# A change to a kernel

A Trainium2 kernel in raw Bass. Each change is traced through the code before it is run; then its result is given, and at the end why.

## The inputs

From the reference program:

~~~python
kernel_name = 'mk_sandwich_d1_jaxref_r4_3dfba7'
~~~

The reference program's inputs, by name, type and shape:

~~~text
L0_attn_hidden_states: float32 [16, 512, 512]
L0_attn_Wq_down: float32 [384, 512]
L0_attn_Wq_up: float32 [512, 384]
L0_attn_Wkv_down: float32 [128, 512]
L0_attn_k_up: float32 [16, 128, 32]
L0_attn_v_up: float32 [16, 128, 32]
L0_attn_Wo: float32 [512, 512]
L0_ffn_gate_up_packed: int32 [2816, 64]
L0_ffn_gate_up_scales: float16 [4, 2816]
L0_ffn_down_packed: int32 [512, 176]
L0_ffn_down_scales: float16 [11, 512]
~~~

## The kernel

This version passes the check below. Parts that the changes do not touch are left out, as marked.

~~~python
from contextlib import ExitStack
import concourse.bass as bass
import numpy as np
from concourse import mybir
B, L, D = 16, 512, 512
H, HD = 16, 32
RQ, RKV = 384, 128
I = 1408
P = 128
NT = L // P
KC = D // P
HG = P // HD
NG = H // HG
MI = I // P
GROUPS = D // P
UNITS = 2 * MI + MI
S_X, S_W, S_WQ, S_W4 = 2.0 ** 4, 2.0 ** 8, 2.0 ** 6, 2.0 ** 6
S_C, S_QK, S_V, S_H = 2.0 ** 4, 2.0 ** 4, 2.0 ** 6, 2.0 ** -8
S_SCORE = S_QK * S_QK
ROW_MAX = 1024.0
FP8_SCALE = 2.0 ** 6
EPS, RMS_EPS = 1e-5, 1e-6
COUNTS = {
    "dense": (0, 14, 44, 44), "freev": (0, 9, 31, 31), "freea": (0, 5, 13, 13), "spare": (0, 4, 8, 8),
    "sparefree": (0, 4, 8, 8), "hi": (0, 13, 17, 17),
    "mx": (0, 64, 64, 64), "mxfree": (0, 64, 64, 64), "mh": (0, 1, 1, 1), "mrow": (0, 16, 16, 16),
    "st": (0, 64, 64, 64), "exp": (0, 64, 64, 64), "pv": (0, 4, 4, 4), "sumc": (0, 4, 4, 4), "oc": (0, 4, 4, 4),
    "on": (0, 4, 4, 4), "oh": (0, 4, 4, 4), "ol": (0, 4, 4, 4), "stk": (0, 384, 384, 384), "xin": (16, 16, 16, 0),
    "xres": (64, 0, 64, 64), "ln1": (4, 4, 4, 0), "ve": (1, 1, 7, 6), "rs": (1, 1, 7, 6),
    "z2": (0, 0, 4, 4), "add2": (0, 0, 4, 4), "ln3": (0, 0, 4, 4), "yn": (0, 0, 4, 4),
    "po": (0, 0, 4, 4), "out0": (16, 0, 32, 32), "out1": (16, 0, 32, 32), "tanh": (0, 0, 11, 11), "hh": (0, 0, 11, 11),
    "hl": (0, 0, 11, 11), "chain": (8, 12, 44, 36),
}
F_EARLY = 7
ATT_JOBS = {"C": 0, "Q": 1, "K": 5, "V": 9, "MT": 13}
BOTH_JOBS = {"WO": 0, "C": 4, "Q": 5, "K": 9, "V": 13, "F": 17, "MT": 17 + 2 * F_EARLY + 1, "F2": 17 + 2 * F_EARLY + 2,
             "D": 18 + 2 * MI}
FFN_JOBS = {"WO": 0, "F": 4, "D": 4 + 2 * MI}
TAKES = {"WO": "a", "C": "v", "Q": "v", "K": "v", "V": "a", "F": "v", "MT": "a", "F2": "v", "D": "a"}
SLOTS = 2 * H
GU_PRODUCTS = 3 * KC
D_PRODUCTS = 3 * MI
D_FIRST = 18
D_TAIL = 12
LN1_SLOT = 13
LATE = MI - F_EARLY - 1
SLOT_WEIGHTS = (9, 7, 5, 4)
def mx_cut(slot):
    n = 2 * F_EARLY * GU_PRODUCTS - GU_PRODUCTS
    return GU_PRODUCTS + n * slot // SLOTS
def mx_done(q):
    return next((s for s in range(SLOTS) if mx_cut(s + 1) >= GU_PRODUCTS * (q + 1)), SLOTS) if q else -1
def exp_cut(slot):
    n = 2 * LATE * GU_PRODUCTS + NT * D_PRODUCTS - D_TAIL
    weight = [SLOT_WEIGHTS[s // 2 % NT] for s in range(SLOTS)]
    return n * sum(weight[:slot]) // sum(weight)
def exp_done(products):
    return next((s for s in range(SLOTS) if exp_cut(s + 1) >= products), SLOTS)
def late_done(m, up):
    return exp_done(GU_PRODUCTS * (2 * (m - F_EARLY - 1) + up + 1))
def down_done(i):
    n = 2 * LATE * GU_PRODUCTS
    return exp_done(n + (D_PRODUCTS + D_FIRST, 2 * D_PRODUCTS, 3 * D_PRODUCTS, 4 * D_PRODUCTS)[i])
def layer_program(nc, x, wq_down, wq_up_t, wkv_down_t, k_up_t, v_up_t, wo_t, gu_packed, gu_scales,
# ... lines 65 to 67 left out
    ACT, ALU = mybir.ActivationFunctionType, mybir.AluOpType
    ctx = ExitStack()
    with ctx:
        def sb(name, shape, dt):
            return ctx.enter_context(nc.sbuf_tensor(name, shape, dt))
# ... lines 73 to 79 left out
        xin = sb("xin", [P, NT, D], f32)
# ... lines 81 to 86 left out
        qst = sb("qst", [P, H, L], f16)
        kst = sb("kst", [P, H, L], f16)
# ... lines 89 to 92 left out
        arena = sb("arena", [P, X20 + 2 * KC * L // 2], f32)
# ... lines 94 to 96 left out
        qk = arena[:, HT0:HT0 + 4 * NG * L // 2].bitcast(f16).rearrange("p (s a b) -> p s a b", s=4, a=NG)
# ... lines 98 to 100 left out
        xn2 = arena[:, O0:X20].rearrange("p (a b) -> p a b", a=NT)
        x2t = arena[:, X20:X20 + KC * L].bitcast(f16).rearrange("p (s a b) -> p s a b", s=2, a=KC)
        GUW, DNW = 2 * MI * (D // 8), KC * (I // 8)
        W = GUW + DNW
# ... lines 105 to 123 left out
        id32 = sb("id32", [P, P], f32)
# ... lines 125 to 135 left out
        def ps(name):
            return ctx.enter_context(nc.psum_tensor(name, [P, 512], f32))
        dense = [ps(f"dense{i}") for i in range(4)]
        score = [ps(f"score{i}") for i in range(2)]
        psO, psSum = ps("psO"), ps("psSum")
        spare = [score[0], score[1], psO, psSum]
        sem = {n: ctx.enter_context(nc.semaphore("s_" + n)) for n in COUNTS}
        s_w = ctx.enter_context(nc.semaphore("s_w"))
        s_w4 = ctx.enter_context(nc.semaphore("s_w4"))
        s_const = ctx.enter_context(nc.semaphore("s_const"))
        s_aug = ctx.enter_context(nc.semaphore("s_aug"))
        s_passed_v = ctx.enter_context(nc.semaphore("s_passed_v"))
        s_passed_t = ctx.enter_context(nc.semaphore("s_passed_t"))
        s_mask = ctx.enter_context(nc.semaphore("s_mask"))
        s_ones = ctx.enter_context(nc.semaphore("s_ones"))
        s_half = ctx.enter_context(nc.semaphore("s_half"))
        s_bits = ctx.enter_context(nc.semaphore("s_bits"))
        s_prep_mm = ctx.enter_context(nc.semaphore("s_prep_mm"))
        s_prep_hi = ctx.enter_context(nc.semaphore("s_prep_hi"))
        s_prep_lo = ctx.enter_context(nc.semaphore("s_prep_lo"))
        s_raw_hi = ctx.enter_context(nc.semaphore("s_raw_hi"))
        s_raw_lo = ctx.enter_context(nc.semaphore("s_raw_lo"))
        s_blk_a = ctx.enter_context(nc.semaphore("s_blk_a"))
        s_blk_v = ctx.enter_context(nc.semaphore("s_blk_v"))
        def val(name, t, k):
            pre, n0, nb, n_last = COUNTS[name]
            if isinstance(t, int) and t == 0:
                return pre + k
            if isinstance(t, int) and t == B:
                return pre + n0 + nb * (B - 2) + n_last + k
            return nb * t + (pre + n0 - nb + k)
        def jobs(t):
            if isinstance(t, int) and t == 0:
                return ATT_JOBS
            return FFN_JOBS if isinstance(t, int) and t == B else BOTH_JOBS
        def job_f(t, m, up):
            q, j = 2 * m + up, jobs(t)
            return j["F2"] + q - 2 * F_EARLY - 1 if "F2" in j and q > 2 * F_EARLY else j["F"] + q
        def taken(eng, t, n):
            j = jobs(t)
            kind_of = lambda n: max((k for k in j if j[k] <= n), key=lambda k: j[k])
            who = TAKES[kind_of(n)] if n >= 0 else "a"
            count = sum(1 for i in range(n + 1) if TAKES[kind_of(i)] == who) if n >= 0 else n + 1
            eng.wait_ge(sem["free" + who], val("free" + who, t, count))
        def bank(t, n):
            pre, n0, nb, n_last = COUNTS["dense"]
            start = 0 if isinstance(t, int) and t == 0 else n0
            return (start + n) % 4
        def terms(w, a, n):
            out_ = []
            for c in range(n):
                out_ += [(w(0, c), a(0, c)), (w(0, c), a(1, c)), (w(1, c), a(0, c))]
            return out_
        def block_of(u, g):
            if u < 2 * MI:
                w0, k = (D // 8) * u + 16 * g, GROUPS * u + g
            else:
                m = u - 2 * MI
                w0, k = GUW + (I // 8) * g + 16 * m, 2 * MI * GROUPS + MI * g + m
            return codes8[:, :, 4 * w0:4 * w0 + 64], k
        def unit_dst(u, s):
            if u < 2 * MI:
                return wgu[:, s, :, P * u:P * u + P]
            return wdn[:, s, u - 2 * MI, :].rearrange("p (a b) -> p a b", a=4)
        block = ctx.enter_context(nc.Block())
        @block.tensor
        def _(pe):
            def open_job(t, n):
                if isinstance(t, int) and t == 0 and n < 4:
                    return
                taken(pe, t, n - 4)
            def products(dst, tt, first=True, last=True):
                for k, (w, a) in enumerate(tt):
                    ins = nc.tensor.matmul(dst, w, a, start=first and k == 0, stop=last and k == len(tt) - 1)
                return ins
            def transposes(c, src):
                for i in range(NT):
                    ins = nc.tensor.transpose(spare[c][:, P * i:P * i + P], src(i), id32[:, :])
                ins.then_inc(sem["spare"], 1)
            def prepare():
                pe.wait_ge(s_const, 64)
                pe.wait_ge(s_ones, 1)
                pe.wait_ge(s_w, 96)
                for c in range(KC):
                    for r in range(3):
                        ins = nc.tensor.matmul(dense[c][:, :], raw_wqd[:, r, P * c:P * c + P], raw_wqu[:, r, :],
                                               start=r == 0, stop=r == 2)
                    ins.then_inc(s_prep_mm, 1)
                for u in range(UNITS):
                    pe.wait_ge(s_prep_lo, u + 1)
                    pe.wait_ge(s_blk_v if u % 2 else s_blk_a, 4 * (u // 2) + 4)
                    for g in range(4):
                        ins = nc.tensor.transpose(dense[u % 4][:, P * g:P * g + P], wblk[:, u % 4, g, :], id32[:, :])
                    ins.then_inc(s_prep_mm, 1)
                pe.wait_ge(s_prep_lo, KC + UNITS)
                pe.wait_ge(s_raw_lo, 4)
            def step(t, att, ffn, nxt):
                j = jobs(t)
                if att:
                    pe.wait_ge(sem["ln1"], val("ln1", t, 0) if not (isinstance(t, int) and t == 0) else 4)
                    for c in range(KC):
                        if c == 2 and ffn:
                            pe.wait_ge(sem["oc"], val("oc", t, 0))
                        transposes(c, lambda i: xin[:, i, P * c:P * c + P])
                if ffn:
                    for part, (lo, hi) in enumerate(((0, 3 * (NG - 1)), (3 * (NG - 1), 3 * NG))):
                        pe.wait_ge(sem["ol"], val("ol", t, part - 1))
                        for i in range(NT):
                            n = j["WO"] + i
                            if part == 0:
                                open_job(t, n)
                            tt = terms(lambda s, c: ot[:, s, c, P * i:P * i + P], lambda s, c: wo[:, s, c, :], NG)
                            ins = products(dense[bank(t, n)][:, :], tt[lo:hi], part == 0, part == 1)
                            if part == 1:
                                ins.then_inc(sem["dense"], 1)
                if att:
                    pe.wait_ge(sem["sparefree"], val("sparefree", t, 4))
                    open_job(t, j["C"])
                    products(dense[bank(t, j["C"])][:, :],
                             terms(lambda s, c: wkv[:, s, c, :], lambda s, c: xt[:, s, c, :], KC)
                             ).then_inc(sem["dense"], 1)
                    for g in range(NG):
                        open_job(t, j["Q"] + g)
                        products(dense[bank(t, j["Q"] + g)][:, :],
                                 terms(lambda s, c: wq[:, s, c, P * g:P * g + P], lambda s, c: xt[:, s, c, :], KC)
                                 ).then_inc(sem["dense"], 1)
                    taken(pe, t, j["C"])
                    for g in range(NG):
                        open_job(t, j["K"] + g)
                        products(dense[bank(t, j["K"] + g)][:, :],
                                 terms(lambda s, c: kup[:, s, P * g:P * g + P], lambda s, c: ct[:, s, :], 1)
                                 ).then_inc(sem["dense"], 1)
                    for i in range(NT):
                        open_job(t, j["V"] + i)
                        products(dense[bank(t, j["V"] + i)][:, :],
                                 terms(lambda s, c: ct[:, s, P * i:P * i + P], lambda s, c: vup[:, s, :], 1)
                                 ).then_inc(sem["dense"], 1)
                if ffn:
                    pe.wait_ge(sem["ln3"], val("ln3", t, 4))
                    for c in range(KC):
                        transposes(c, lambda i: xn2[:, i, P * c:P * c + P])
                    pe.wait_ge(sem["sparefree"], val("sparefree", t, 8 if att else 4))
                def ffn_up(m, up, a, b):
                    n = job_f(t, m, up)
                    if a == 0:
                        open_job(t, n)
                    col = I * up + P * m
                    tt = terms(lambda s, c: wgu[:, s, c, col:col + P], lambda s, c: x2t[:, s, c, :], KC)
                    ins = products(dense[bank(t, n)][:, :], tt[a:b], a == 0, b == 12)
                    if b == 12:
                        ins.then_inc(sem["dense"], 1)
                def ffn_down(i, a, b):
                    n = j["D"] + i
                    if a == 0:
                        open_job(t, n)
                    tt = terms(lambda s, m: ht[:, s, m, P * i:P * i + P], lambda s, m: wdn[:, s, m, :], MI)
                    pe.wait_ge(sem["hl"], val("hl", t, (b + 2) // 3))
                    ins = products(dense[bank(t, n)][:, :], tt[a:b], a == 0, b == D_PRODUCTS)
                    if b == D_PRODUCTS:
                        ins.then_inc(sem["dense"], 1)
                def run_early(a, b):
                    for q in range(2 * F_EARLY):
                        lo, hi = max(a, GU_PRODUCTS * q), min(b, GU_PRODUCTS * (q + 1))
                        if lo < hi:
                            ffn_up(q // 2, q % 2, lo - GU_PRODUCTS * q, hi - GU_PRODUCTS * q)
# ... lines 301 to 312 left out
                        start += last - first
                if not att:
                    for m in range(MI):
                        ffn_up(m, 0, 0, 12)
                        ffn_up(m, 1, 0, 12)
                    for i in range(NT):
                        ffn_down(i, 0, D_PRODUCTS)
                    return
                if ffn:
                    run_early(0, mx_cut(0))
                if isinstance(t, int) and t == 0:
                    pe.wait_ge(s_aug, 32)
                pe.wait_ge(sem["stk"], val("stk", t, 384))
                for h in range(H):
                    for i in range(NT):
                        k = NT * h + i
                        if k >= 2:
                            pe.wait_ge(sem["mxfree"], val("mxfree", t, k - 1))
                        nc.tensor.matmul(score[k % 2][:, 0:P * (i + 1)], qst[0:P - 1, h, P * i:P * i + P],
                                         kst[0:P - 1, h, 0:P * (i + 1)], start=True, stop=True).then_inc(sem["mx"], 1)
                        if ffn and i % 2 == 1:
                            run_early(mx_cut(k // 2), mx_cut(k // 2 + 1))
                if ffn:
                    ffn_up(F_EARLY, 0, 0, GU_PRODUCTS)
                pe.wait_ge(sem["mh"], val("mh", t, 1))
                open_job(t, j["MT"])
                pe.sem_inc(s_passed_t, 1)
                nc.tensor.transpose(dense[bank(t, j["MT"])][0:H * NT, 0:P // 2].bitcast(f16), mh[:, :],
                                    id16[:, :]).then_inc(sem["dense"], 1)
                if ffn:
                    ffn_up(F_EARLY, 1, 0, GU_PRODUCTS)
                pe.wait_ge(sem["mrow"], val("mrow", t, 16))
                for s in range(NG * NT):
                    g, kt = s // NT, s % NT
                    wide = L - P * kt
                    for a in range(HG):
                        h, e = HG * g + a, HG * s + a
                        if e >= 2:
                            pe.wait_ge(sem["exp"], val("exp", t, e - 1))
                        nc.tensor.matmul(score[e % 2][:, 0:wide], kst[:, h, P * kt:P * kt + P],
                                         qst[:, h, P * kt:L], start=True, stop=False)
                        nc.tensor.matmul(score[e % 2][:, 0:P], idbig[:, :], tri_sb[:, :],
                                         start=False, stop=True).then_inc(sem["st"], 1)
                        if ffn and a % 2 == 1:
                            run_late(exp_cut(e // 2), exp_cut(e // 2 + 1))
                    pe.wait_ge(sem["exp"], val("exp", t, HG * s + HG))
                    if kt == 0 and g > 0:
                        pe.wait_ge(sem["oc"], val("oc", t, g))
                    for a in range(HG):
                        nc.tensor.matmul(psO[HD * a:HD * a + HD, P * kt:L], v[:, kt, HD * (HG * g + a):HD * (HG * g + a) + HD],
# ... lines 363 to 366 left out
                    if kt == NT - 1:
                        ins.then_inc(sem["pv"], 1)
                if ffn:
                    run_late(exp_cut(SLOTS), exp_cut(SLOTS) + D_TAIL)
# ... lines 371 to 377 left out
        def _(act):
            def prepare():
                act.wait_ge(s_w, 96)
                for n, (dst, src) in enumerate(((kup[:, 0, :], raw_kup), (vup[:, 0, :], raw_vup),
                                                (wkv[:, 0, :, :], raw_wkv), (wo[:, 0, :, :], raw_wo))):
                    nc.scalar.activation(dst, src, ACT.Copy, scale=S_W).then_inc(s_raw_hi, 1)
                def dequantise(u):
                    act.wait_ge(s_bits, 7)
                    if u >= 4:
                        act.wait_ge(s_prep_mm, KC + u - 3)
                    for g in range(4):
                        src, k = block_of(u, g)
                        nc.scalar.activation(wblk[:, u % 4, g, :].rearrange("p (j e) -> p e j", e=2), src, ACT.Copy,
                                             scale=sc32[:, k:k + 1]).then_inc(s_blk_a, 1)
                def high(n, dst, src, scale):
                    act.wait_ge(s_prep_mm, n + 1)
                    nc.scalar.activation(dst, src, ACT.Copy, scale=scale).then_inc(s_prep_hi, 1)
                for c in range(KC):
                    high(c, wq[:, 0, c, :], dense[c][:, :], S_WQ)
# ... lines 397 to 401 left out
            def step(t, att, ffn, nxt):
                j = jobs(t)
                n_spare = [0]
                def high(n, dst, scale):
                    act.wait_ge(sem["dense"], val("dense", t, n + 1))
                    nc.scalar.activation(dst, dense[bank(t, n)][:, :], ACT.Copy, scale=scale).then_inc(sem["hi"], 1)
                def high_spare(c, dst, scale):
                    n_spare[0] += 1
                    act.wait_ge(sem["spare"], val("spare", t, n_spare[0]))
                    nc.scalar.activation(dst, spare[c][:, :], ACT.Copy, scale=scale).then_inc(sem["hi"], 1)
                def tanh(m):
                    if m >= 2:
                        act.wait_ge(sem["hl"], val("hl", t, m - 1))
                    n = job_f(t, m, 0)
                    act.wait_ge(sem["dense"], val("dense", t, n + 1))
                    nc.scalar.activation(tb[:, m % 2, :], dense[bank(t, n)][:, :], ACT.Tanh,
                                         scale=0.5 / (S_X * S_W4)).then_inc(sem["tanh"], 1)
                def h_high(m):
                    taken(act, t, job_f(t, m, 1))
                    nc.scalar.activation(ht[:, 0, m, :], tb[:, m % 2, :], ACT.Copy).then_inc(sem["hh"], 1)
                def o_copy(g):
                    act.wait_ge(sem["pv"], val("pv", t, g + 1))
                    if ffn or g > 0:
                        act.wait_ge(sem["ol"], val("ol", t, g))
                    nc.scalar.activation(rec[:, :], psSum[:, :], ACT.Copy).then_inc(sem["sumc"], 1)
                    nc.scalar.activation(osb[:, :], psO[:, :], ACT.Copy).then_inc(sem["oc"], 1)
                def o_high(g):
                    act.wait_ge(sem["on"], val("on", t, g + 1))
                    nc.scalar.activation(ot[:, 0, g, :], rec[:, :], ACT.Copy).then_inc(sem["oh"], 1)
                def y_copy(i):
                    n = j["D"] + i
                    act.wait_ge(sem["dense"], val("dense", t, n + 1))
                    act.wait_ge(sem[f"out{i % 2}"], val(f"out{i % 2}", t, 16 * (i // 2)))
                    nc.scalar.activation(stage[:, i % 2, :], dense[bank(t, n)][:, :], ACT.Copy).then_inc(sem["freea"], 1)
                if att:
                    for c in range(KC):
                        high_spare(c, xt[:, 0, c, :], S_X)
                if ffn:
                    for i in range(NT):
                        n = j["WO"] + i
                        act.wait_ge(sem["dense"], val("dense", t, n + 1))
                        nc.scalar.activation(z[:, i, :], dense[bank(t, n)][:, :], ACT.Copy).then_inc(sem["freea"], 1)
                if att:
                    high(j["C"], ct[:, 0, :], S_C / (S_X * S_W))
                    for g in range(NG):
                        high(j["Q"] + g, qk[:, 0, g, :], HD ** -0.5 * S_QK / (S_X * S_WQ))
                    for g in range(NG):
                        high(j["K"] + g, qk[:, 2, g, :], S_QK / (S_C * S_W))
                    if ffn:
                        act.wait_ge(sem["add2"], val("add2", t, 4))
                    for i in range(NT):
                        n = j["V"] + i
                        act.wait_ge(sem["dense"], val("dense", t, n + 1))
                        nc.scalar.activation(v[:, i, :], dense[bank(t, n)][:, :], ACT.Copy,
                                             scale=S_V / (S_C * S_W)).then_inc(sem["freea"], 1)
                if ffn:
                    for c in range(KC):
                        high_spare(c, x2t[:, 0, c, :], S_X)
                if not att:
                    for m in range(MI):
                        tanh(m)
                        h_high(m)
                    for i in range(NT):
                        y_copy(i)
                    return
                if ffn:
                    for m in range(F_EARLY):
                        tanh(m)
                        h_high(m)
                n = j["MT"]
                act.wait_ge(sem["dense"], val("dense", t, n + 1))
                nc.scalar.activation(mrow[:, :], dense[bank(t, n)][0:H * NT, 0:P // 2].bitcast(f16), ACT.Copy
                                     ).then_inc(sem["freea"], 1)
                if ffn:
                    tanh(F_EARLY)
                    h_high(F_EARLY)
                for e in range(HG * NG * NT):
                    s, slot = e // HG, e // 2
                    wide = L - P * (s % NT)
                    act.wait_ge(sem["st"], val("st", t, e + 1))
                    nc.scalar.activation(prob[:, e % HG, 0:wide], score[e % 2][:, 0:wide], ACT.Exp,
                                         scale=1.0 / S_SCORE).then_inc(sem["exp"], 1)
# ... lines 484 to 511 left out
        def _(dve):
            chain = [0]
            def link(t, ins):
                chain[0] += 1
                ins.then_inc(sem["chain"], 1)
            def apart():
                dve.sem_inc(s_passed_v, 1)
            def linked(t):
                dve.wait_ge(sem["chain"], chain[0] if t is None else val("chain", t, chain[0]))
            def moments(t, name, src, tiles, ready=None):
                for i in tiles:
                    if ready:
                        ready(i)
                    link(t, nc.vector.bn_stats(st6[name][:, i, :], src(i)))
                linked(t)
                apart()
                for i in tiles:
                    link(t, nc.vector.bn_aggr(mv[name][:, i, :], st6[name][:, i, :]))
                linked(t)
            def normalise(name, dst, src, i):
                return nc.vector.tensor_scalar(dst, src, mv[name][:, i, 0:1], rs[name][:, i:i + 1],
                                               ALU.subtract, ALU.mult)
            def prepare():
                nc.vector.memset(ones[:, :], 1.0).then_inc(s_ones, 1)
                nc.vector.memset(half[:, :], -0.5).then_inc(s_half, 1)
                dve.wait_ge(s_w4, 64)
                def bits(ins):
                    ins.then_inc(s_bits, 1)
                ts = nc.vector.tensor_scalar
                bits(ts(bits1, packed, 0x07070707, 2, ALU.bitwise_and, ALU.logical_shift_left))
# ... lines 542 to 550 left out
                dve.wait_ge(s_bits, 7)
                def low(n, dst, src, scale, hi):
                    dve.wait_ge(s_prep_hi, n + 1)
                    nc.vector.scalar_tensor_tensor(dst, src, scale, hi, ALU.mult, ALU.subtract).then_inc(s_prep_lo, 1)
                def dequantise(u):
                    if u >= 4:
                        dve.wait_ge(s_prep_mm, KC + u - 3)
                    for g in range(4):
                        src, k = block_of(u, g)
                        nc.vector.tensor_scalar(wblk[:, u % 4, g, :].rearrange("p (j e) -> p e j", e=2), src,
                                                sc32[:, k:k + 1], None, ALU.mult).then_inc(s_blk_v, 1)
                for c in range(KC):
                    low(c, wq[:, 1, c, :], dense[c][:, :], S_WQ, wq[:, 0, c, :])
                for n, (dst, src, hi) in enumerate(((kup[:, 1, :], raw_kup, kup[:, 0, :]),
# ... lines 565 to 569 left out
                    dve.wait_ge(s_raw_hi, n + 1)
                    nc.vector.scalar_tensor_tensor(dst, src, S_W, hi, ALU.mult, ALU.subtract).then_inc(s_raw_lo, 1)
                dequantise(1)
                for u in range(UNITS):
                    if u % 2 == 0 and u + 3 < UNITS:
                        dequantise(u + 3)
                    low(KC + u, unit_dst(u, 1), dense[u % 4][:, :].rearrange("p (a b) -> p a b", a=4), 1.0,
                        unit_dst(u, 0))
                dve.wait_ge(sem["xin"], 16)
                moments(None, "ln1", lambda i: xin[:, i, :], range(NT))
                nc.vector.tensor_scalar(ve["ln1"][:, :], mv["ln1"][:, :, 1], EPS, None, ALU.add).then_inc(sem["ve"], 1)
                dve.wait_ge(sem["rs"], 1)
                for i in range(NT):
                    normalise("ln1", xin[:, i, :], xin[:, i, :], i).then_inc(sem["ln1"], 1)
            def step(t, att, ffn, nxt):
                j = jobs(t)
                chain[0] = 0
                n_ve = [0]
                n_spare = [0]
                his = {"P1": 0, "C": 4, "Q": 5, "K": 9, "X2": 13 if att else 0}
                def low(kind, i, dst, scale, hi):
                    if kind in ("P1", "X2"):
                        n_spare[0] += 1
                        dve.wait_ge(sem["spare"], val("spare", t, n_spare[0]))
                        src, done = spare[i], sem["sparefree"]
                    else:
                        n = j[kind] + i
                        dve.wait_ge(sem["dense"], val("dense", t, n + 1))
                        src, done = dense[bank(t, n)], sem["freev"]
                    dve.wait_ge(sem["hi"], val("hi", t, his[kind] + i + 1))
                    nc.vector.scalar_tensor_tensor(dst, src[:, :], scale, hi, ALU.mult, ALU.subtract).then_inc(done, 1)
                def ask_rstd(name):
                    n_ve[0] += 1
                    scale = {"ln1": 1.0, "ln2": (S_V * S_W) ** 2, "ln3": 1.0}[name]
                    nc.vector.tensor_scalar(ve[name][:, :], mv[name][:, :, 1], EPS * scale, None,
                                            ALU.add).then_inc(sem["ve"], 1)
                def gate(m):
                    n = job_f(t, m, 0)
                    dve.wait_ge(sem["tanh"], val("tanh", t, m + 1))
                    nc.vector.scalar_tensor_tensor(tb[:, m % 2, :], tb[:, m % 2, :], 1.0, dense[bank(t, n)][:, :],
                                                   ALU.add, ALU.mult).then_inc(sem["freev"], 1)
                def up(m):
                    n = job_f(t, m, 1)
                    dve.wait_ge(sem["dense"], val("dense", t, n + 1))
                    taken(dve, t, job_f(t, m, 0))
                    nc.vector.scalar_tensor_tensor(tb[:, m % 2, :], tb[:, m % 2, :], S_H / (2 * (S_X * S_W4) ** 2),
                                                   dense[bank(t, n)][:, :], ALU.mult, ALU.mult).then_inc(sem["freev"], 1)
                def o_norm(g):
                    dve.wait_ge(sem["sumc"], val("sumc", t, g + 1))
                    link(t, nc.vector.reciprocal(rec[:, :], rec[:, :]))
                    dve.wait_ge(sem["oc"], val("oc", t, g + 1))
                    linked(t)
                    nc.vector.tensor_tensor(rec[:, :], rec[:, :], osb[:, :], ALU.mult).then_inc(sem["on"], 1)
                def y_moments(i):
                    taken(dve, t, j["D"] + i)
                    moments(t, "lo", lambda i: stage[:, i % 2, :], [i])
                    mean, var, q = mv["lo"][:, i, 0:1], mv["lo"][:, i, 1:2], ve["lo"][:, i:i + 1]
                    link(t, nc.vector.tensor_tensor(q, mean, mean, ALU.mult))
                    linked(t)
                    link(t, nc.vector.tensor_scalar(q, q, EPS, EPS * RMS_EPS * (S_H * S_W4) ** 2, ALU.mult, ALU.add))
                    linked(t)
                    n_ve[0] += 1
                    nc.vector.scalar_tensor_tensor(q, var, 1.0 + EPS, q, ALU.mult, ALU.add).then_inc(sem["ve"], 1)
                def y_norm(i):
                    dve.wait_ge(sem["rs"], val("rs", t, n_y[0] + i + 1))
                    normalise("lo", stage[:, i % 2, :], stage[:, i % 2, :], i).then_inc(sem["yn"], 1)
                if att:
                    for c in range(KC):
                        low("P1", c, xt[:, 1, c, :], S_X, xt[:, 0, c, :])
                if ffn:
                    moments(t, "ln2", lambda i: z[:, i, :], range(NT), lambda i: taken(dve, t, j["WO"] + i))
                    ask_rstd("ln2")
                if att:
                    low("C", 0, ct[:, 1, :], S_C / (S_X * S_W), ct[:, 0, :])
                if ffn:
                    dve.wait_ge(sem["rs"], val("rs", t, 1))
                    for i in range(NT):
                        normalise("ln2", z[:, i, :], z[:, i, :], i).then_inc(sem["z2"], 1)
                if att:
                    for g in range(NG - 1):
                        low("Q", g, qk[:, 1, g, :], HD ** -0.5 * S_QK / (S_X * S_WQ), qk[:, 0, g, :])
                if ffn:
                    moments(t, "ln3", lambda i: x1[:, i, :], range(NT),
                            lambda i: dve.wait_ge(sem["add2"], val("add2", t, i + 1)))
                    ask_rstd("ln3")
                if att:
                    low("Q", NG - 1, qk[:, 1, NG - 1, :], HD ** -0.5 * S_QK / (S_X * S_WQ), qk[:, 0, NG - 1, :])
                    for g in range(NG):
                        low("K", g, qk[:, 3, g, :], S_QK / (S_C * S_W), qk[:, 2, g, :])
                if ffn:
                    dve.wait_ge(sem["rs"], val("rs", t, 2))
                    for i in range(NT):
                        normalise("ln3", xn2[:, i, :], x1[:, i, :], i).then_inc(sem["ln3"], 1)
                    n_ve[0] = 2
                    for c in range(KC):
                        low("X2", c, x2t[:, 1, c, :], S_X, x2t[:, 0, c, :])
                n_y = [3 if nxt else 2]
                if not att:
                    for m in range(MI):
                        gate(m)
                        up(m)
# ... lines 671 to 700 left out
                for slot in range(SLOTS):
                    if nxt and slot == LN1_SLOT:
                        dve.wait_ge(sem["xin"], val("xin", t, 16))
                        moments(t, "ln1", lambda i: xin[:, i, :], range(NT))
                        ask_rstd("ln1")
                        n_ln1 = n_ve[0]
                    if nxt and LN1_SLOT + 2 <= slot < LN1_SLOT + 2 + NT:
                        i = slot - LN1_SLOT - 2
                        dve.wait_ge(sem["rs"], val("rs", t, n_ln1))
                        normalise("ln1", xin[:, i, :], xin[:, i, :], i).then_inc(sem["ln1"], 1)
                    if ffn:
                        for m in range(F_EARLY + 1, MI):
# ... lines 713 to 737 left out
        def _(pool):
            def power(t, name, k, i0=0, i1=NT):
                pool.wait_ge(sem["ve"], k if t is None else val("ve", t, k))
                nc.gpsimd.tensor_tensor(rs[name][:, i0:i1], ve[name][:, i0:i1], half[:, 0:i1 - i0],
                                        ALU.pow).then_inc(sem["rs"], 1)
            def step(t, att, ffn, nxt):
                k = 0
                if ffn:
# ... lines 746 to 753 left out
                def h_low(m):
                    pool.wait_ge(sem["hh"], val("hh", t, m + 1))
                    nc.gpsimd.tensor_tensor(ht[:, 1, m, :], tb[:, m % 2, :], ht[:, 0, m, :],
                                            ALU.subtract).then_inc(sem["hl"], 1)
                def o_low(g):
                    pool.wait_ge(sem["oh"], val("oh", t, g + 1))
                    nc.gpsimd.tensor_tensor(ot[:, 1, g, :], rec[:, :], ot[:, 0, g, :],
                                            ALU.subtract).then_inc(sem["ol"], 1)
                def y_add(i):
                    pool.wait_ge(sem["yn"], val("yn", t, i + 1))
                    nc.gpsimd.tensor_tensor(stage[:, i % 2, :], stage[:, i % 2, :], x1[:, i, :],
                                            ALU.add).then_inc(sem["po"], 1)
# ... lines 766 to 804 left out
                step(t, True, True, True)
            step(B - 1, True, True, False)
            step(B, False, True, False)
        @block.sync
        def _(sp):
            rows = lambda a: a.rearrange("(i p) d -> p i d", p=P)
            def step(t, att, ffn, nxt):
                j = jobs(t)
                if nxt:
                    sp.wait_ge(sem["spare"], val("spare", t, 4))
                    sp.dma_start(xin[:, :, :], rows(x[t + 1, :, :])).then_inc(sem["xin"], 16)
                if att:
                    for last, hi, dst, slots in ((j["Q"] + 3, 0, qst, (0, 1, 0)), (j["K"] + 3, 2, kst, (0, 0, 1))):
                        taken(sp, t, last)
                        for slot, s in enumerate(slots):
                            for a in range(HG):
                                sp.dma_start(
                                    dst[HD * slot:HD * slot + HD, :, :].rearrange("p (g a) l -> p g a l", a=HG)[:, :, a, :],
                                    qk[HD * a:HD * a + HD, hi + s, :, :]).then_inc(sem["stk"], 16)
                    taken(sp, t, j["MT"])
                    sp.dma_start(qst[P - 1:P, :, :].rearrange("p h (i q) -> p (h i) q", q=P),
                                 mrow[:, :]).then_inc(sem["mrow"], 16)
                if ffn:
                    for i in range(NT):
                        sp.wait_ge(sem["po"], val("po", t, i + 1))
                        sp.dma_start(out[t - 1, P * i:P * i + P, :], stage[:, i % 2, :]).then_inc(sem[f"out{i % 2}"], 16)
                        if att:
                            sp.dma_start(x1[:, i, :], x[t, P * i:P * i + P, :]).then_inc(sem["xres"], 16)
            sp.sem_inc(sem["out0"], 16)
            sp.sem_inc(sem["out1"], 16)
            sp.dma_start(raw_wqd, wq_down.rearrange("(r p) d -> p r d", p=P)).then_inc(s_w, 16)
# ... lines 836 to 840 left out
            for k, (dst, src) in enumerate((
# ... lines 842 to 844 left out
                    (sc16[:, 2 * MI * GROUPS:].rearrange("p (u g) -> p u g", g=MI), dn_scales.rearrange("(u p) g -> p u g", p=P)))):
                sp.dma_start(dst, src).then_inc(s_w4, 16)
            for dst, src in ((tri_sb, tri), (id32, eye32), (id16, eye16), (idbig, eye_big)):
                sp.dma_start(dst[:, :], src).then_inc(s_const, 16)
            sp.dma_start(xin[:, :, :], rows(x[0, :, :])).then_inc(sem["xin"], 16)
            for i in range(NT):
                sp.dma_start(x1[:, i, :], x[0, P * i:P * i + P, :]).then_inc(sem["xres"], 16)
            sp.wait_ge(s_prep_lo, KC)
            sp.wait_ge(s_raw_lo, 4)
            sp.dma_start(qst[96:P - 1, :, :], aug_q[0:HD - 1, :, :]).then_inc(s_aug, 16)
            sp.dma_start(kst[96:P, :, :], aug_k).then_inc(s_aug, 16)
            step(0, True, False, True)
            with sp.Fori(1, B - 1) as t:
# ... lines 858 to 880 left out
def kernel(L0_attn_hidden_states, L0_attn_Wq_down, L0_attn_Wq_up, L0_attn_Wkv_down, L0_attn_k_up, L0_attn_v_up,
# ... lines 882 to 897 left out
    aps = {n: nc.dram_tensor(n, v.shape, mybir.dt.from_np(v.dtype), kind="ExternalInput").ap() for n, v in arrays.items()}
    out = nc.dram_tensor("out", (B, L, D), mybir.dt.float32, kind="ExternalOutput").ap()
# ... lines 900 to 904 left out
~~~

## The check

Each version is built for the chip and then run in the instruction-level simulator with its race detector on. The run must end, and the outputs must be finite and agree with the reference within bounds. A version can fail by a data race, a semaphore race, a deadlock, NaN or inf, wrong values, a read of memory that it has not written, or a refusal by the build. The simulator fills memory that was never written with NaN and refuses most reads of bytes that still belong to an earlier tile. The race detector takes semaphore waits and drains, with what follows from them, as order. Queue order serves between TensorE's matmuls and transposes, except in the row-tile case below; on another engine it does not order a compute instruction's write after an earlier compute instruction's read, whatever the distance. It also counts as data races, when nothing orders them, two engines on one PSUM bank and 32-partition quadrant, reads included; two matmuls from different row tiles of one tiling mode into one bank and quadrant; and two Pool instructions in which different Q7 cores both read or both write the same 16 partitions, the cores being counted from each operand's start partition. A wait on an engine's compute instruction covers its earlier compute instructions. Most reads of SBUF or PSUM bytes last written under another tensor's name are refused, padding included.

## Change 1, to the kernel above

~~~diff
--- before.py
+++ after.py
@@ -25,18 +25,18 @@
     "sparefree": (0, 4, 8, 8), "hi": (0, 13, 17, 17),
     "mx": (0, 64, 64, 64), "mxfree": (0, 64, 64, 64), "mh": (0, 1, 1, 1), "mrow": (0, 16, 16, 16),
     "st": (0, 64, 64, 64), "exp": (0, 64, 64, 64), "pv": (0, 4, 4, 4), "sumc": (0, 4, 4, 4), "oc": (0, 4, 4, 4),
-    "on": (0, 4, 4, 4), "oh": (0, 4, 4, 4), "ol": (0, 4, 4, 4), "stk": (0, 384, 384, 384), "xin": (16, 16, 16, 0),
+    "on": (0, 4, 4, 4), "oh": (0, 4, 4, 4), "ol": (0, 4, 4, 4), "kstk": (0, 192, 192, 192), "qstk0": (0, 192, 192, 192), "qstk1": (0, 192, 192, 192), "xin": (16, 16, 16, 0),
     "xres": (64, 0, 64, 64), "ln1": (4, 4, 4, 0), "ve": (1, 1, 7, 6), "rs": (1, 1, 7, 6),
     "z2": (0, 0, 4, 4), "add2": (0, 0, 4, 4), "ln3": (0, 0, 4, 4), "yn": (0, 0, 4, 4),
     "po": (0, 0, 4, 4), "out0": (16, 0, 32, 32), "out1": (16, 0, 32, 32), "tanh": (0, 0, 11, 11), "hh": (0, 0, 11, 11),
     "hl": (0, 0, 11, 11), "chain": (8, 12, 44, 36),
 }
 F_EARLY = 7
-ATT_JOBS = {"C": 0, "Q": 1, "K": 5, "V": 9, "MT": 13}
-BOTH_JOBS = {"WO": 0, "C": 4, "Q": 5, "K": 9, "V": 13, "F": 17, "MT": 17 + 2 * F_EARLY + 1, "F2": 17 + 2 * F_EARLY + 2,
+ATT_JOBS = {"C": 0, "Q": 1, "K": 2, "Q1": 6, "V": 9, "MT": 13}
+BOTH_JOBS = {"WO": 0, "C": 4, "Q": 5, "K": 6, "Q1": 10, "V": 13, "F": 17, "MT": 17 + 2 * F_EARLY + 1, "F2": 17 + 2 * F_EARLY + 2,
              "D": 18 + 2 * MI}
 FFN_JOBS = {"WO": 0, "F": 4, "D": 4 + 2 * MI}
-TAKES = {"WO": "a", "C": "v", "Q": "v", "K": "v", "V": "a", "F": "v", "MT": "a", "F2": "v", "D": "a"}
+TAKES = {"WO": "a", "C": "v", "Q": "v", "K": "v", "Q1": "v", "V": "a", "F": "v", "MT": "a", "F2": "v", "D": "a"}
 SLOTS = 2 * H
 GU_PRODUCTS = 3 * KC
 D_PRODUCTS = 3 * MI
@@ -171,6 +171,8 @@
         def job_f(t, m, up):
             q, j = 2 * m + up, jobs(t)
             return j["F2"] + q - 2 * F_EARLY - 1 if "F2" in j and q > 2 * F_EARLY else j["F"] + q
+        def job_q(t, g):
+            return jobs(t)["Q"] if g == 0 else jobs(t)["Q1"] + g - 1
         def taken(eng, t, n):
             j = jobs(t)
             kind_of = lambda n: max((k for k in j if j[k] <= n), key=lambda k: j[k])
@@ -254,35 +256,47 @@
                     products(dense[bank(t, j["C"])][:, :],
                              terms(lambda s, c: wkv[:, s, c, :], lambda s, c: xt[:, s, c, :], KC)
                              ).then_inc(sem["dense"], 1)
-                    for g in range(NG):
-                        open_job(t, j["Q"] + g)
-                        products(dense[bank(t, j["Q"] + g)][:, :],
+                    def job_products_q(g):
+                        n = job_q(t, g)
+                        open_job(t, n)
+                        products(dense[bank(t, n)][:, :],
                                  terms(lambda s, c: wq[:, s, c, P * g:P * g + P], lambda s, c: xt[:, s, c, :], KC)
                                  ).then_inc(sem["dense"], 1)
+                    job_products_q(0)
                     taken(pe, t, j["C"])
                     for g in range(NG):
                         open_job(t, j["K"] + g)
                         products(dense[bank(t, j["K"] + g)][:, :],
                                  terms(lambda s, c: kup[:, s, P * g:P * g + P], lambda s, c: ct[:, s, :], 1)
                                  ).then_inc(sem["dense"], 1)
+                    for g in range(1, NG):
+                        job_products_q(g)
                     for i in range(NT):
                         open_job(t, j["V"] + i)
                         products(dense[bank(t, j["V"] + i)][:, :],
                                  terms(lambda s, c: ct[:, s, P * i:P * i + P], lambda s, c: vup[:, s, :], 1)
                                  ).then_inc(sem["dense"], 1)
                 if ffn:
-                    pe.wait_ge(sem["ln3"], val("ln3", t, 4))
-                    for c in range(KC):
-                        transposes(c, lambda i: xn2[:, i, P * c:P * c + P])
-                    pe.wait_ge(sem["sparefree"], val("sparefree", t, 8 if att else 4))
+                    for i in range(NT):
+                        pe.wait_ge(sem["ln3"], val("ln3", t, i + 1))
+                        for c in range(KC):
+                            ins = nc.tensor.transpose(spare[c][:, P * i:P * i + P], xn2[:, i, P * c:P * c + P],
+                                                      id32[:, :])
+                            if i == NT - 1:
+                                ins.then_inc(sem["spare"], 1)
                 def ffn_up(m, up, a, b):
                     n = job_f(t, m, up)
                     if a == 0:
                         open_job(t, n)
                     col = I * up + P * m
                     tt = terms(lambda s, c: wgu[:, s, c, col:col + P], lambda s, c: x2t[:, s, c, :], KC)
-                    ins = products(dense[bank(t, n)][:, :], tt[a:b], a == 0, b == 12)
-                    if b == 12:
+                    for c in range(KC if m == 0 and not up else 0):
+                        pe.wait_ge(sem["sparefree"], val("sparefree", t, (4 if att else 0) + c + 1))
+                        products(dense[bank(t, n)][:, :], tt[3 * c:3 * c + 2], c == 0, False)
+                        ins = products(dense[bank(t, n)][:, :], tt[3 * c + 2:3 * c + 3], False, c == KC - 1)
+                    if m or up:
+                        ins = products(dense[bank(t, n)][:, :], tt[a:b], a == 0, b == GU_PRODUCTS)
+                    if b == GU_PRODUCTS:
                         ins.then_inc(sem["dense"], 1)
                 def ffn_down(i, a, b):
                     n = j["D"] + i
@@ -322,10 +336,13 @@
                     run_early(0, mx_cut(0))
                 if isinstance(t, int) and t == 0:
                     pe.wait_ge(s_aug, 32)
-                pe.wait_ge(sem["stk"], val("stk", t, 384))
+                pe.wait_ge(sem["kstk"], val("kstk", t, 192))
+                pe.wait_ge(sem["qstk0"], val("qstk0", t, 192))
                 for h in range(H):
                     for i in range(NT):
                         k = NT * h + i
+                        if k == NT * H // 2:
+                            pe.wait_ge(sem["qstk1"], val("qstk1", t, 192))
                         if k >= 2:
                             pe.wait_ge(sem["mxfree"], val("mxfree", t, k - 1))
                         nc.tensor.matmul(score[k % 2][:, 0:P * (i + 1)], qst[0:P - 1, h, P * i:P * i + P],
@@ -443,10 +460,11 @@
                         nc.scalar.activation(z[:, i, :], dense[bank(t, n)][:, :], ACT.Copy).then_inc(sem["freea"], 1)
                 if att:
                     high(j["C"], ct[:, 0, :], S_C / (S_X * S_W))
-                    for g in range(NG):
-                        high(j["Q"] + g, qk[:, 0, g, :], HD ** -0.5 * S_QK / (S_X * S_WQ))
+                    high(job_q(t, 0), qk[:, 0, 0, :], HD ** -0.5 * S_QK / (S_X * S_WQ))
                     for g in range(NG):
                         high(j["K"] + g, qk[:, 2, g, :], S_QK / (S_C * S_W))
+                    for g in range(1, NG):
+                        high(job_q(t, g), qk[:, 0, g, :], HD ** -0.5 * S_QK / (S_X * S_WQ))
                     if ffn:
                         act.wait_ge(sem["add2"], val("add2", t, 4))
                     for i in range(NT):
@@ -586,7 +604,7 @@
                 chain[0] = 0
                 n_ve = [0]
                 n_spare = [0]
-                his = {"P1": 0, "C": 4, "Q": 5, "K": 9, "X2": 13 if att else 0}
+                his = {"P1": 0, "C": 4, "Q": 5, "K": 6, "Q1": 10, "X2": 13 if att else 0}
                 def low(kind, i, dst, scale, hi):
                     if kind in ("P1", "X2"):
                         n_spare[0] += 1
@@ -646,16 +664,17 @@
                     for i in range(NT):
                         normalise("ln2", z[:, i, :], z[:, i, :], i).then_inc(sem["z2"], 1)
                 if att:
-                    for g in range(NG - 1):
-                        low("Q", g, qk[:, 1, g, :], HD ** -0.5 * S_QK / (S_X * S_WQ), qk[:, 0, g, :])
+                    low("Q", 0, qk[:, 1, 0, :], HD ** -0.5 * S_QK / (S_X * S_WQ), qk[:, 0, 0, :])
+                    for g in range(NG):
+                        low("K", g, qk[:, 3, g, :], S_QK / (S_C * S_W), qk[:, 2, g, :])
+                    low("Q1", 0, qk[:, 1, 1, :], HD ** -0.5 * S_QK / (S_X * S_WQ), qk[:, 0, 1, :])
                 if ffn:
                     moments(t, "ln3", lambda i: x1[:, i, :], range(NT),
                             lambda i: dve.wait_ge(sem["add2"], val("add2", t, i + 1)))
                     ask_rstd("ln3")
                 if att:
-                    low("Q", NG - 1, qk[:, 1, NG - 1, :], HD ** -0.5 * S_QK / (S_X * S_WQ), qk[:, 0, NG - 1, :])
-                    for g in range(NG):
-                        low("K", g, qk[:, 3, g, :], S_QK / (S_C * S_W), qk[:, 2, g, :])
+                    for g in range(2, NG):
+                        low("Q1", g - 1, qk[:, 1, g, :], HD ** -0.5 * S_QK / (S_X * S_WQ), qk[:, 0, g, :])
                 if ffn:
                     dve.wait_ge(sem["rs"], val("rs", t, 2))
                     for i in range(NT):
@@ -814,13 +833,17 @@
                     sp.wait_ge(sem["spare"], val("spare", t, 4))
                     sp.dma_start(xin[:, :, :], rows(x[t + 1, :, :])).then_inc(sem["xin"], 16)
                 if att:
-                    for last, hi, dst, slots in ((j["Q"] + 3, 0, qst, (0, 1, 0)), (j["K"] + 3, 2, kst, (0, 0, 1))):
+                    half_g = NG // 2
+                    for last, hi, dst, slots, done, lo_g, hi_g in (
+                            (j["K"] + NG - 1, 2, kst, (0, 0, 1), "kstk", 0, NG),
+                            (job_q(t, half_g - 1), 0, qst, (0, 1, 0), "qstk0", 0, half_g),
+                            (job_q(t, NG - 1), 0, qst, (0, 1, 0), "qstk1", half_g, NG)):
                         taken(sp, t, last)
                         for slot, s in enumerate(slots):
                             for a in range(HG):
                                 sp.dma_start(
-                                    dst[HD * slot:HD * slot + HD, :, :].rearrange("p (g a) l -> p g a l", a=HG)[:, :, a, :],
-                                    qk[HD * a:HD * a + HD, hi + s, :, :]).then_inc(sem["stk"], 16)
+                                    dst[HD * slot:HD * slot + HD, :, :].rearrange("p (g a) l -> p g a l", a=HG)[:, lo_g:hi_g, a, :],
+                                    qk[HD * a:HD * a + HD, hi + s, lo_g:hi_g, :]).then_inc(sem[done], 16)
                     taken(sp, t, j["MT"])
                     sp.dma_start(qst[P - 1:P, :, :].rearrange("p h (i q) -> p (h i) q", q=P),
                                  mrow[:, :]).then_inc(sem["mrow"], 16)
~~~

### Trace

1. The hunks in order.
 - COUNTS drops "stk" (384) and adds "kstk", "qstk0" and "qstk1", 192 each.
 - ATT_JOBS, BOTH_JOBS and TAKES split Q: one Q job, four K, then three "Q1". `job_q` maps g to a job.
 - PE: job order Q0, K0-3, Q1-3. The xn2 transposes are interleaved by row tile i and the whole-group `sparefree` wait is removed. `ffn_up` for m=0, up=0 waits per c. The `stk` wait becomes `kstk` + `qstk0` at the start and `qstk1` at k=32.
 - ACT: order of `high` on qk. DVE: `his`, and the order of `low` around the ln3 moments.
 - SP: stacking DMAs in three groups, K first, then Q for g=0,1, then Q for g=2,3.

2. Job numbering. BOTH: C=4, Q=5, K=6..9, Q1=10..12, V=13..16, F=17. ATT: C=0, Q=1, K=2..5, Q1=6..8, V=9. Both are dense with no gap, and 14 dense jobs remain for t=0. Every Q1 job is kind "v", so the nine v jobs C..Q1 still give 9 `freev`. The counts agree.

3. Does the DVE order match the order assumed by `taken`? DVE runs `low` C, Q0, K0..K3, `low("Q1", 0)`, then the ln3 moments, then `low("Q1", 1)` and `low("Q1", 2)`. That is job order. ACT's `high` order is four P1, C (5th), Q0 (6th), K (7th-10th), Q1 (11th-13th). `his` gives Q 5, K 6, Q1 10, so `low("Q1", 1)` waits for 12, which is g=2. Each pairing is right.

4. Could the new order cycle? The K products wait `taken(pe, t, j["C"])`, and DVE runs `low("C", ...)` before any Q or K. V+2 is job 15 and waits for job 11, which DVE releases after the ln3 moments. Those wait on `add2`. The moments need no V job, and ACT's `add2` wait comes after all `high` on Q1. The printed waits show no cycle; Pool's add code is left out.

5. Interleaved transposes. For i=0..3, PE waits ln3 ≥ i+1 and writes spare[c] columns 128i..128i+127 for c=0..3. The increment comes at i=3 for c=0,1,2,3, so `spare` reaches 5,6,7,8, as DVE's and ACT's `n_spare` expect. TensorE matmuls complete in program order, per the Trainium skill's tensor engine page, so at 5 bank 0 is full and no further transpose writes it. DVE and ACT then read bank 0 while PE writes bank 1. ACT and DVE on the same spare bank are kept apart by `dve.wait_ge(sem["hi"], ...)`.

6. Removed `sparefree` wait. Score banks 0 and 1 are spare[0] and spare[1], so the mx matmuls need it. `ffn_up(0, 0, ...)` waits `sparefree` at 4+c+1, up to 8, and `run_early(0, mx_cut(0))` precedes the mx loop. mx_cut(0)=12, so q=0 arrives whole with a=0, b=12, and the loop that ignores a and b issues every product once. start is true only at c=0, first product; stop only at c=3. Each c reads x2t slices 0 and 1 of that c, released by that `sparefree`. In the not-att step the base is 0. Sound.

7. xn2 shares the arena, perhaps with xt or ot (offset lines left out). DVE's `normalise("ln3", ...)` still follows `low("Q1", 2)`, whose dense wait is for the last Q product. All reads of xt and the earlier WO reads of ot therefore precede it.

8. SP stacking. Each group is 3 slots × 4 a = 12 DMAs × 16 = 192. `taken` for job 9, job 10 and job 12 waits for DVE `low`, which itself waited for ACT `high`, so qk is written before it is read. Source and destination slices are both [32, 2, 512] for the halves. PE reads heads 0..7 (g=0,1) for k<32, and `qstk1` is awaited at k == 4*16//2 = 32, where head 8 begins. Reads of qst are covered.

9. What else hung on the old 384 wait? qk is `arena[:, HT0:HT0 + 4 * NG * L // 2]`, and HT0 names the ht base. The ht line itself is left out, but its use is ht[:, s, m, :] with s=2, MI=11, L=512 in f16. One (s, m) block is 256 words, as is one (s, g) block of qk. So ht[0, m] lies on qk block m: m=0 is s0g0, m=1 is s0g1, m=2 is s0g2, m=3 is s0g3. ACT's `h_high(m)` overwrites qk, and must come after the stacking DMAs have read it.

10. Which wait ordered that? `h_high(m)` has only `taken(act, t, job_f(t, m, 1))`, met by DVE's `up(m)`, which waits for PE's dense job q=2m+1. In the old code every q ≥ 1 completed on PE after `stk` 384, so all reads of qk were finished. Now PE has waited only for `kstk` and `qstk0` until k=32.

11. When do q=1, 3, 5 and 7 finish? n = 2·7·12 − 12 = 156, and mx_cut(s) = 12 + 156s//32. q=5 (m=2, up) needs 72 products. mx_cut(12) = 12+58 = 70 and mx_cut(13) = 12+63 = 75, so it ends in slot 12, after k=25. That is before k=32. q=7 needs 96: mx_cut(17) = 94 and mx_cut(18) = 99, so slot 17, k=35, after the wait.

12. So m=0 and m=1 write s0g0 and s0g1, read by the `qstk0` group, which is awaited. h_low(0) writes ht[1, 0] = block 11 = s2g3, covered by `kstk`. m=3 and later are behind `qstk1`. But `h_high(2)` writes block 2 = qk[:, 0, 2, :], which the `qstk1` DMAs read (s=0, lo_g=2), and is released by a matmul at k=25.

13. Is there another path from `qstk1` completion to `h_high(2)`? `tanh(2)` waits `hl` at 1 and dense job q=4, earlier still. DVE's `gate(2)` and `up(2)` wait on tanh and dense. SP waits on no `qstk1`. Its later `taken(sp, t, j["MT"])` and mrow DMA come after, and the DMA page of the Trainium skill says only the full completion semaphore shows a DMA has finished. Parts of the DVE slot loop and PE's `run_late` are left out, but the chain PE dense q=5 → DVE `up(2)` → ACT `h_high(2)` has no printed wait on `qstk1`.

14. Weighing. The first step with ffn and att is t=1; t=0 has no `h_high`. There, ACT's write of ht[:, 0, 2, :] and the SP DMA reads of qk[:, 0, 2, :] have no order. The detector counts waits, not elapsed time, so a DMA that happens to be early does not help. Numbering, semaphore totals, PSUM and the transposes hold. The remaining doubt is the unseen ht line. The forecast is a data race in SBUF between the `qstk1` reads and `h_high(2)`.

Verdict before the run: it fails with a data race (chance of passing: 10 in 100).

### Result

The version failed with a data race.

~~~text
RaceCondition: Single-core race (core 0)
WRITE(arena) without proper synchronization with prior op READ(arena) that updates s_qstk1 to 336, but this WRITE only waited on s_qstk1 >= 192. The prior op is SDMA packets on HWDGE queue of SP (qSPDynamicHW) engines 0,1,2,3,4,5,6,7,8,9,10,11,12,13,14,15 (#92 on engine 0).
Prior Instruction I-8726 :  SP DMACopy out=[dt.float16@qst_set+528384:[[8192, 32], [2048, 2], [1, 512]]] in=[dt.float16@arena_set+5120:[[27648, 32], [512, 2], [1, 512]]] queue=qSPDynamicHW mode=Copy oob_is_err=True cce_op=AluOpType.bypass single_packet=False ant_dge_precooked=False  update:S[s_qstk1]+=16
Current Instruction I-5064 : ACT Activation wait:S[s_freev]>=R[Activation_tmp_5061] out=[dt.float16@arena_set+5120:[[27648, 128], [1, 512]]] in=[dt.float32@tb_set:[[1024, 128], [1, 512]], 0, 1, 0] func=ActivationFunctionType.Copy  update:S[s_hh]++1
~~~

## Trying a fix

Steps 9 to 13 found this: the read at offset 5120 is the ninth `qstk1` DMA at t=1 (192 + 144 = 336), and the ACT write is `h_high(2)`. ACT needs its own wait there; waiting in PE's loop would delay products for one ACT write.

~~~diff
--- before.py
+++ after.py
@@ -435,4 +435,6 @@
                                          scale=0.5 / (S_X * S_W4)).then_inc(sem["tanh"], 1)
                 def h_high(m):
+                    if att and m == NG // 2:
+                        act.wait_ge(sem["qstk1"], val("qstk1", t, 192))
                     taken(act, t, job_f(t, m, 1))
                     nc.scalar.activation(ht[:, 0, m, :], tb[:, m % 2, :], ACT.Copy).then_inc(sem["hh"], 1)
~~~

ACT now waits for all twelve `qstk1` DMAs before ht block 2; blocks 0 and 1 rest on `qstk0`, and later blocks follow on ACT. SP issues those DMAs before its MT wait, needing no `h_high`, so no cycle appears. The `att` test spares step B, which has no stacking. The next step's increments follow ACT's later `high`, so the count stays ordered. A second fault, hidden in left-out lines, is the remaining risk. Chance of passing: 88 in 100.

The patched version passed the check.

The run confirms that ACT's own wait on `qstk1` orders the reported write after the stacking reads, and that no other fault or deadlock shows; the patched version was not run on a chip. It cures the fault and keeps the split Q groups. It gives up only the freedom of `h_high(2)`, of later ACT work and of what waits on either, to run before the twelve DMAs finish. PE could wait instead, before the product that ends q=5, but its score matmuls would then wait too.

## Why change 1 failed

The rule is the race detector's: an engine's write must be ordered after a DMA's earlier read of the same bytes by waits or drains, directly or through a chain. Before the change PE waited for all 384 of `stk` before any q ≥ 1, which put every `h_high` behind all stacking. The DMA page of the Trainium skill says that only the full count shows a DMA has landed, so on a chip the ACT write could replace bytes that a late DMA has yet to read.

The trace in hindsight. Step 12 decided it, on the counts of step 11, and both hold on a recount: q=5 ends in slot 12, with 70 and 75 around 72.

Step 9 inferred the shared base of `ht` and `qk` from the name `HT0`, since the `ht` line is left out. The message settles the overlap: the ACT write and the s=0, g=2 read both start at 5120. Step 13 left the unprinted slot loop and `run_late` open; the message's "only waited on s_qstk1 >= 192" settles that no hidden wait helped. Pool's add code in step 4 stays unseen, but the patched version met no deadlock.

To carry over. When one DMA completion wait is split so that part of it comes later, list every write that overwrites the source buffer and check that each one to bytes which the later DMAs read is still ordered, directly or through a chain, after those DMAs complete.
